# A change to a kernel

A Trainium2 kernel in raw Bass. Each change is traced through the code before it is run; then its result is given, and at the end why.

## The inputs

From the reference program:

~~~python
kernel_name = 'mk_adaln_d2_jaxref_r8_d1f6f8'
~~~

The reference program's inputs, by name, type and shape:

~~~text
L0_attn_x: float32 [16, 512, 128]
L0_attn_in_proj_w: float32 [128, 512]
L0_attn_conv_w: float32 [4, 1, 256]
L0_attn_conv_b: float32 [256]
L0_attn_x_proj_w: float32 [256, 48]
L0_attn_dt_proj_w: float32 [16, 256]
L0_attn_dt_proj_b: float32 [256]
L0_attn_A_log: float32 [256, 16]
L0_attn_D: float32 [256]
L0_attn_out_proj_w: float32 [256, 128]
L0_ffn_gate_w: float32 [8, 128]
L0_ffn_w1: float32 [8, 128, 512]
L0_ffn_b1: float32 [8, 512]
L0_ffn_w2: float32 [8, 512, 128]
L0_ffn_b2: float32 [8, 128]
L0_c: float32 [16, 128]
L0_wmod: float32 [128, 768]
L1_attn_Wq: float32 [128, 16, 64]
L1_attn_Wk: float32 [128, 16, 64]
L1_attn_Wv: float32 [128, 16, 64]
L1_attn_Wo: float32 [16, 64, 128]
L1_attn_proj: float32 [64, 64]
L1_attn_W1: float32 [128, 512]
L1_attn_b1: float32 [512]
L1_attn_W2: float32 [512, 128]
L1_attn_b2: float32 [128]
L1_attn_ln1_g: float32 [128]
L1_attn_ln1_b: float32 [128]
L1_attn_ln2_g: float32 [128]
L1_attn_ln2_b: float32 [128]
L1_ffn_gate_w: float32 [16, 128]
L1_ffn_w1: float32 [16, 64, 128]
L1_ffn_w2: float32 [16, 128, 64]
L1_ffn_sfc1: float32 [256, 128]
L1_ffn_sfc2: float32 [256, 128]
L1_ffn_sfc3: float32 [128, 256]
L1_c: float32 [16, 128]
L1_wmod: float32 [128, 768]
~~~

## The kernel

This version passes the check below. Parts that the changes do not touch are left out, as marked.

~~~python
from contextlib import ExitStack
import concourse.bass as bass
from concourse import mybir
F32 = mybir.dt.float32
F32R = mybir.dt.float32r
BF16 = mybir.dt.bfloat16
U32 = mybir.dt.uint32
ALU = mybir.AluOpType
ACT = mybir.ActivationFunctionType
AX = mybir.AxisListType
RMAX = bass.bass_isa.ReduceOp.max
P = 128
NB, T, D = 16, 512, 128
J = T // P
DI = 256
G = DI // P
NS = 16
# ... lines 18 to 28 left out
SC = 256 // P
EPS_MOD = 1e-5
EPS_ENC = 1e-6
# ... lines 32 to 41 left out
KEEP, KEEP_N = columns([("ident", P), ("iota", E1), ("wv", HD)])
# ... lines 43 to 54 left out
        self.sem, self.per = sem, per
    def __call__(self, batch, n):
        return self.sem, batch * self.per + n
class Chain:
    def __init__(self, eng, signal):
        self.eng, self.step_of, self.n, self.batch = eng, signal, 0, None
# ... lines 61 to 63 left out
    def step(self, ins):
        self.n += 1
        ins.then_inc(self.step_of.sem, 1)
        self.eng.wait_ge(*self.step_of(self.batch, self.n))
# ... lines 68 to 75 left out
        self.sums, self.stats, self.veps, self.rstd, self.xhat, self.turned, self.out = (
            sig(name + "_" + n, 1) for n in ("sums", "stats", "veps", "rstd", "xhat", "turned", "out"))
def hold(eng, passed):
    eng.sem_inc(passed, 1)
def norm_dve(dve, ln, src, it, passed):
    norm_stats(dve, ln, src, it, passed)
    norm_apply(dve, ln, src, it)
# ... lines 83 to 92 left out
def norm_apply(dve, ln, src, it):
    dve.wait_ge(*ln.rstd(it, 1))
    for j in range(J):
        last = dve.tensor_scalar(ln.xh[:, j, :], src[:, j, :], ln.mv[:, j, 0:1], ln.rs[:, j:j + 1],
                                 ALU.subtract, ALU.mult)
    last.then_inc(ln.xhat.sem, 1)
def norm_pool(pool, ln, half, it, passed):
    pool.wait_ge(*ln.stats(it, 1))
    hold(pool, passed)
    pool.tensor_scalar(ln.ve[:, :], ln.mv[:, :, 1], ln.eps, None, ALU.add).then_inc(ln.veps.sem, 1)
    pool.wait_ge(*ln.veps(it, 1))
    pool.tensor_tensor(ln.rs[:, :], ln.ve[:, :], half[:, 0:J], ALU.pow).then_inc(ln.rstd.sem, 1)
def norm_pe(pe, ln, ps, ident, it):
    pe.wait_ge(*ln.xhat(it, 1))
    for j in range(J):
        last = pe.transpose(ps[:, j * P:(j + 1) * P], ln.xh[:, j, :], ident)
    last.then_inc(ln.turned.sem, 1)
# ... lines 110 to 113 left out
def mid(ap, n):
    return ap.unsqueeze(1).to_broadcast([ap.shape[0], n, ap.shape[1]])
def inner(ap, m):
    return ap.unsqueeze(2).to_broadcast([ap.shape[0], ap.shape[1], m])
def adaln_depth2(nc, x, keep, once, one, two, pick16, pickd, out):
    ctx = ExitStack()
    with ctx:
# ... lines 121 to 128 left out
        def sig(name, per):
            return Signal(sem(name), per)
# ... lines 131 to 142 left out
        ident, iota, wv = (keep_sb[:, KEEP[n][0]:KEEP[n][0] + KEEP[n][1]] for n in ("ident", "iota", "wv"))
# ... lines 144 to 150 left out
        banks = [ctx.enter_context(nc.psum_tensor(f"bank{n}", [P, T], F32))[:, :] for n in range(2)]
        pair = ctx.enter_context(nc.psum_tensor("banks23", [P, 2, T], F32))
        banks += [pair[:, n, :] for n in range(2)]
        banks += [ctx.enter_context(nc.psum_tensor(f"bank{n}", [P, T], F32))[:, :] for n in range(4, 8)]
        with ExitStack() as part:
# ... lines 156 to 164 left out
            w_in, c_ready, fold, mods, gates, chain_s, gr_ready, gr_out, done_s, setup_dve = (
                sem(n) for n in ("setup_in", "c_ready", "folded", "mods", "gates", "gate_chain", "gate_rows_ready",
                                 "gate_rows_out", "folds_kept", "setup_dve"))
            with nc.Block() as block:
# ... lines 169 to 182 left out
                def _(act):
                    act.wait_ge(w_in, 32)
                    act.activation(sc[:, :], W("c0", 0, 2 * NB), ACT.Silu).then_inc(c_ready, 1)
# ... lines 186 to 190 left out
                def _(pe):
# ... lines 192 to 210 left out
                    last.then_inc(gates, 1)
                @block.vector
                def _(dve):
# ... lines 214 to 219 left out
                    dve.wait_ge(gates, 1)
# ... lines 221 to 231 left out
        with ExitStack() as part:
# ... lines 233 to 285 left out
            x2 = sb("x2", [P, J, D])
# ... lines 287 to 296 left out
            w_in, a_exp, a_neg, init, passed = (sem(n) for n in ("w1_in", "a_exp", "a_neg", "init1", "passed1"))
# ... lines 298 to 316 left out
            SLOTS = NS + 2
# ... lines 318 to 322 left out
            GATES = 2
# ... lines 324 to 339 left out
            keys = [(f"{name}{m}", done, m + 1) for m in range(2 * J)
# ... lines 341 to 365 left out
            with nc.Block() as block:
                @block.sync
                def _(sp):
# ... lines 369 to 389 left out
                    sp.wait_ge(*x2_out(NB, 0))
                    sp.wait_ge(*h3_out(NB, 0))
                    sp.wait_ge(*kv_out(NB, 0))
                @block.scalar
                def _(act):
# ... lines 395 to 398 left out
                    def modulate1(n):
                        act.wait_ge(*L1.turned(n, 1))
# ... lines 401 to 446 left out
                    def modulate2(b):
                        act.wait_ge(*L2.turned(b, 1))
# ... lines 449 to 454 left out
                    def keep_gates(b):
                        act.wait_ge(*gturn(b, 1))
                        act.wait_ge(*b2ps(b, 0))
                        act.activation(gT[:, :], bank1("gates")[:, 0:P], ACT.Copy).then_inc(gT_ok.sem, 1)
# ... lines 459 to 464 left out
                    def modulate3(b):
                        act.wait_ge(*L3.turned(b, 1))
# ... lines 467 to 544 left out
                def _(pool):
# ... lines 546 to 562 left out
                    def second_residual(b):
# ... lines 564 to 570 left out
                        pool.tensor_tensor(x2[:, :, :], x1[:, :, :], facc[:, :, :], ALU.add).then_inc(x2_ok.sem, 1)
# ... lines 572 to 586 left out
                    def step(a, b, n):
                        for slot in range(END):
                            if b is not None:
                                if slot == 0:
                                    norm_pool(pool, L2, half, b, passed)
                                if slot in PRODS:
                                    add_expert(PRODS[slot], b)
                                if slot == max(PRODS):
                                    second_residual(b)
                                if slot == NORM3:
                                    norm_pool(pool, L3, half, b, passed)
                            if n is not None and slot == NORM1:
                                norm_pool(pool, L1, half, n, passed)
                            if a is not None and slot > 0:
                                add_state(slot - 1, a)
                        if b is not None:
                            largest_key(b)
                    sweep(pool, step)
                @block.tensor
                def _(pe):
# ... lines 607 to 649 left out
                    def gate_logits(b):
# ... lines 651 to 657 left out
                        last.then_inc(logits.sem, 1)
                    def turn_gates(b):
                        pe.wait_ge(*gw(b, 1))
                        free1(pe, "gates", b)
                        pe.transpose(bank1("gates")[:, 0:P], gp[:, :, :].rearrange("p j e -> p (j e)"),
                                     ident).then_inc(gturn.sem, 1)
# ... lines 664 to 766 left out
                def _(dve):
# ... lines 768 to 797 left out
                    def positive(g, n):
# ... lines 799 to 801 left out
                        dve.tensor_scalar(dt[:, g, :], banks[1 - g][:, :], dtb[:, g:g + 1], 0.0,
                                          ALU.add, ALU.max).then_inc(dtmax.sem, 1)
                    def softplus(a):
                        dve.wait_ge(*dtln(a, 1))
                        dve.wait_ge(*dtmax(a, G))
                        dve.tensor_tensor(dt[:, :, :], dt[:, :, :], ax[:, :, :], ALU.add).then_inc(dt_ok.sem, 1)
# ... lines 808 to 816 left out
                    def state(k, a):
                        dve.wait_ge(*u_ok(a, k + 1))
                        dve.wait_ge(*z_ok(a, k))
                        for g in range(G):
                            dve.wait_ge(*dec_ok(a, G * k + g + 1))
                            dve.tensor_tensor_scan(h[:, g, :], dec[:, k % 2, g, :], u[:, g, :], 0.0,
                                                   ALU.mult, ALU.add).then_inc(scan.sem, 1)
# ... lines 824 to 832 left out
                    def first_residual(a):
# ... lines 834 to 836 left out
                        dve.tensor_tensor(ao[:, :, :], bank1("oproj").rearrange("p (j d) -> p j d", j=J),
                                          mid(ga[:, :], J), ALU.mult).then_inc(ao_ok.sem, 1)
                        dve.wait_ge(*ao_ok(a, 1))
                        dve.wait_ge(*r_in(a, 16))
                        dve.tensor_tensor(x1[:, :, :], x1[:, :, :], ao[:, :, :], ALU.add).then_inc(x1_ok.sem, 1)
                    def gates(b):
                        dve.wait_ge(*logits(b, 1))
# ... lines 844 to 878 left out
                    def key_tile(m, b):
# ... lines 880 to 882 left out
                        dve.tensor_reduce(ssq[:, m, :], sq[:, m % 2, :].rearrange("p (h k) -> p h k", h=8),
                                          AX.X, ALU.add).then_inc(ssum.sem, 1)
# ... lines 885 to 888 left out
                        dve.scalar_tensor_tensor(
                            Ek[:, j, s * T:(s + 1) * T].rearrange("p (h k) -> p h k", h=8),
                            inner(ssq[:, m, :], DH), -DIAG, dash, ALU.mult, ALU.add).then_inc(ush.sem, 1)
                    def step(a, b, n):
# ... lines 893 to 933 left out
                        if b is not None:
                            dve.wait_ge(*call(b, 0))
                            dve.tensor_reduce(bmx[:, :], mxs[:, :], AX.X, ALU.max).then_inc(bmx_ok.sem, 1)
# ... lines 937 to 949 left out
        sweep_two(nc, ctx, sem, sig, sbuf, banks, pair, ident, iota, wv, pq, modc, ones, half, mxrun, nmx, two, pickd,
                  gate_rows, x2_dram, h3_dram, kv_dram, out_v)
def sweep_two(nc, ctx, sem, sig, sbuf, banks, pair, ident, iota, wv, pq, modc, ones, half, mxrun, nmx, two, pickd,
              gate_rows, x2_dram, h3_dram, kv_dram, out_v):
    with ExitStack() as part:
# ... lines 955 to 972 left out
        h3 = sb("h3", [P, T])
        h3h = sb("h3h", [P, T], F32R)
        h3l = sb("h3l", [P, T], F32R)
        kvl = sb("kvl", [P, PR * VW + 1])
        sfac = sb("sfac", [P, 1])
        hsum = sb("hsum", [P, 1])
# ... lines 979 to 994 left out
        x2 = sb("x2s", [P, J, D])
        gab = sb("gab", [P, 2, D])
        gg = sb("gg", [P, D])
        gbe = sb("gbe", [P, D])
# ... lines 999 to 1001 left out
        t6 = sb("t6", [P, J, D])
        x3 = sb("x3", [P, J, D])
# ... lines 1004 to 1019 left out
        NX = MC + SC
# ... lines 1021 to 1025 left out
        w_in, init, nmx_ok, passed, w_high, w_low = (
            sem(n) for n in ("w2_in", "init2", "nmx_ok", "passed2", "w_high", "w_low"))
        h3_in, kv_in, x2_in, gab_in, res_out = (sig(n, 16) for n in ("h3_in", "kv_in", "x2_in", "gab_in", "res_out"))
        gab_in.per = 32
        L5, L6, L7 = (Norm(sb, sig, n, e) for n, e in (("n5", EPS_ENC), ("n6", EPS_ENC), ("n7", EPS_MOD)))
        M = 2 * J
        (sf, hsb, vsps, evs_ok, kvb_ok, qps, qd, qsq, qss, qu, qe, qt, qT_ok, num, rd_ok, at_ok, att, aT_ok,
# ... lines 1033 to 1041 stand in the diff
             ("w1ps", FC), ("vb_ok", FC), ("ee_ok", FC), ("em_ok", FC), ("he", FC), ("w2ps", 1), ("gg_ok", 1), ("t6a", 1),
# ... lines 1043 to 1054 stand in the diff
                ringC += [(f"a{t - 3}", aT_ok, t - 2)]
# ... lines 1056 to 1062 stand in the diff
            place = {name: n for n, (name, _, _) in enumerate(uses)}
            def bank(name):
                return banks[first + place[name] % size]
            def free(pe, name, b):
                n = place[name]
                if n >= size:
                    _, done, count = uses[n - size]
                    pe.wait_ge(*done(b, count))
                else:
                    back = max(k for k in range(len(uses)) if k % size == n % size)
                    _, done, _ = uses[back]
                    pe.wait_ge(*done(b, 0))
            return bank, free
        bankC, freeC = make_ring(ringC, 0, 2)
        bankD, freeD = make_ring(ringD, 5, 2)
# ... lines 1078 to 1093 stand in the diff
                sp.dma_start(two_sb[:, :], two).then_inc(w_in, 16)
                sp.dma_start(pick[:, :, :], pickd).then_inc(w_in, 16)
                def load_keys(c):
                    sp.wait_ge(*qd(c, 0))
                    sp.dma_start(h3[:, :], h3_dram[c]).then_inc(h3_in.sem, 16)
                    sp.wait_ge(*kvb_ok(c, 0))
                    sp.dma_start(kvl[:, :], kv_dram[c]).then_inc(kv_in.sem, 16)
                def load_feed(d):
                    sp.wait_ge(*x3_ok(d, 0))
                    sp.dma_start(x2[:, :, :].rearrange("p j d -> p (j d)"), x2_dram[d]).then_inc(x2_in.sem, 16)
# ... lines 1104 to 1115 left out
                with sp.Fori(2, NB - 1) as i:
# ... lines 1117 to 1119 left out
                for d in (NB - 2, NB - 1):
                    load_feed(d)
                    store(d)
                sp.wait_ge(*res_out(NB, 0))
            @block.scalar
            def _(act):
# ... lines 1126 to 1131 left out
                def key_halves(c):
                    act.wait_ge(*h3_in(c, 16))
                    act.wait_ge(*qd(c, 0))
                    act.activation(h3h[:, :], h3[:, :], ACT.Copy).then_inc(h3_high.sem, 1)
# ... lines 1136 to 1142 left out
                def keys(c):
                    act.wait_ge(*kv_in(c, 16))
                    act.wait_ge(*kvb_ok(c, 0))
                    act.activation(sfac[:, :], kvl[:, PR * VW:], ACT.Exp, bias=nmx[:, 0:1]).then_inc(sf.sem, 1)
                    for s in range(2):
                        act.wait_ge(*vsps(c, s + 1))
                        act.activation(evs[:, s * T:(s + 1) * T], bankC(f"vs{s}")[:, :], ACT.Copy,
                                       scale=EPS_FEAT).then_inc(evs_ok.sem, 1)
# ... lines 1151 to 1155 left out
                def keep_quotient(m, c):
                    act.wait_ge(*att(c, m + 1))
                    act.wait_ge(*wo_ok(c, m - 1 if m >= 2 else 0))
                    act.activation(aT[:, m % 2, :], bankC(f"a{m}")[:, :], ACT.Copy).then_inc(aT_ok.sem, 1)
                def first_norm(d):
                    act.wait_ge(*L5.turned(d, 1))
                    act.wait_ge(*w2ps(d, 0))
                    act.activation(o1T[:, :], bankD("turn5")[:, :], ACT.Identity, scale=g1, bias=be1)\
                       .then_inc(L5.out.sem, 1)
                    act.wait_ge(*L5.out(d, 1))
                    act.activation(o1h[:, :], o1T[:, :], ACT.Copy).then_inc(o1_high.sem, 1)
                def elu(f, d):
                    act.wait_ge(*w1ps(d, f + 1))
                    act.wait_ge(*he(d, f - 1 if f >= 2 else 0))
                    act.activation(vb[:, f % 2, :], bankD(f"w{f}")[:, :], ACT.Identity,
                                   bias=b1c[:, f:f + 1]).then_inc(vb_ok.sem, 1)
                    act.wait_ge(*em_ok(d, f + 1))
                    act.activation(ee[:, f % 2, :], ee[:, f % 2, :], ACT.Exp).then_inc(ee_ok.sem, 1)
                def modulate(d):
                    act.wait_ge(*L7.turned(d, 1))
                    act.wait_ge(*xps(d, 0))
                    act.wait_ge(*yps(d, 0))
                    act.activation(hT4[:, :], bankD("turn7")[:, :], ACT.Identity, scale=modc[:, 1, d, 3:4],
                                   bias=modc[:, 1, d, 2:3]).then_inc(L7.out.sem, 1)
                    act.wait_ge(*L7.out(d, 1))
                    act.activation(h4h[:, :], hT4[:, :], ACT.Copy).then_inc(h4_high.sem, 1)
                def gates(d):
                    act.wait_ge(*gd_ok(d, 1))
                    act.activation(gex[:, :], gd[:, :], ACT.Exp).then_inc(gex_ok.sem, 1)
                def keep_dispatch(d):
                    act.wait_ge(*dtp(d, 1))
                    act.wait_ge(*yps(d, 0))
                    act.activation(dT[:, :], bankD("dT")[0:96, :], ACT.Copy).then_inc(dT_ok.sem, 1)
                    act.wait_ge(*d_rem(d, 1))
                    act.activation(dRb[64:96, :], dR[64:96, :], ACT.Copy).then_inc(d_remb.sem, 1)
                def tanh(q, d):
                    act.wait_ge(*xps(d, q + 1))
# ... lines 1193 to 1228 stand in the diff
                pool.memset(kvb[:, :, :], 0.0).then_inc(init, 1)
# ... lines 1230 to 1249 stand in the diff
                        norm_pool(pool, L7, half, d, passed)
                    if c is not None:
                        norm_pool(pool, L5, half, c, passed)
                    if d is not None:
                        pool.wait_ge(*fin(d, 1))
                        pool.wait_ge(*res_out(d, 0))
                        pool.tensor_tensor(ob[:, :, :], x3[:, :, :], fo[:, :, :], ALU.add).then_inc(ob_ok.sem, 1)
                sweep(pool, step)
            @block.tensor
            def _(pe):
                pe.wait_ge(w_in, 32)
                pe.wait_ge(w_low, (SPLIT_N + HD) // T)
                def query(m, c, name):
                    j, s = divmod(m, 2)
                    done = qps if name == "q" else qd
# ... lines 1265 to 1268 left out
                    if m == 0:
                        pe.wait_ge(*h3_low(c, 1))
                    freeC(pe, f"{name}{m}", c)
                    split_product(pe, bankC(f"{name}{m}"), (h3h[:, j * P:(j + 1) * P], h3l[:, j * P:(j + 1) * P]),
                                  w).then_inc(done.sem, 1)
                def value_sums(c):
                    pe.wait_ge(*hsb(c, 1))
                    for s in range(2):
                        freeC(pe, f"vs{s}", c)
                        pe.matmul(bankC(f"vs{s}")[:, :], hsB[:, :], wv[:, s * T:(s + 1) * T],
                                  start=True, stop=True).then_inc(vsps.sem, 1)
                def residual(c):
                    pe.wait_ge(*L5.xhat(c, 0))
                    for j in range(J):
                        pe.matmul(banks[4][:, j * D:(j + 1) * D], h3[:, j * P:(j + 1) * P], ident,
                                  start=(j == 0), stop=False, skip_group_check=True)
                def turn_features(m, c):
                    freeC(pe, f"t{m}", c)
                    pe.wait_ge(*qe(c, m + 1))
                    for k in range(4):
                        last = pe.transpose(bankC(f"t{m}")[:, k * P:(k + 1) * P],
                                            uq[:, m % 2, k * P:(k + 1) * P], ident)
                    last.then_inc(qt.sem, 1)
                def numerators(m, c):
                    s = m % 2
                    pe.wait_ge(*qT_ok(c, m + 1))
                    pe.wait_ge(*kvb_ok(c, 1))
                    pe.wait_ge(*at_ok(c, m))
                    for k in range(4):
                        at_k = (k % 2) * 2 * HW
                        last = pe.matmul(pair[:, k // 2, at_k:at_k + 2 * HW], qT[:, m % 2, k * P:(k + 1) * P],
                                         kvb[:, 4 * s + k, :], start=True, stop=True)
                    last.then_inc(num.sem, 1)
                def turn_quotient(m, c):
# ... lines 1303 to 1307 left out
                    last.then_inc(att.sem, 1)
                def output(m, c):
                    j, s = divmod(m, 2)
                    pe.wait_ge(*aT_ok(c, m + 1))
# ... lines 1312 to 1315 left out
                    last.then_inc(wo_ok.sem, 1)
                def feed_first(f, d):
                    if f == 0:
                        pe.wait_ge(*o1_low(d, 1))
                    freeD(pe, f"w{f}", d)
                    split_product(pe, bankD(f"w{f}"), halves("w1", f * P, P), (o1h[:, :], o1l[:, :]))\
                        .then_inc(w1ps.sem, 1)
                def feed_second(f, d):
                    if f == 0:
# ... lines 1325 to 1327 left out
                        for j in range(J):
                            pe.matmul(banks[7][:, j * D:(j + 1) * D], o1T[:, j * P:(j + 1) * P], ident,
# ... lines 1330 to 1336 left out
                def logits(d):
                    freeD(pe, "lg", d)
                    pe.wait_ge(*L7.out(d, 1))
                    for j in range(J):
                        last = pe.matmul(bankD("lg")[:, j * E1:(j + 1) * E1], hT4[:, j * P:(j + 1) * P], gatew,
                                         start=True, stop=True)
                    last.then_inc(lg_ok.sem, 1)
                def turn_dispatch(d):
                    freeD(pe, "dT", d)
                    pe.wait_ge(*disp_ok(d, 1))
                    for j in range(J):
                        last = pe.transpose(bankD("dT")[0:96, j * P:(j + 1) * P],
                                            disp[:, j, :, :].rearrange("p k e -> p (k e)"), ident)
                    last.then_inc(dtp.sem, 1)
                def hidden(q, d):
                    w = halves("s1", q * P, P) if q < SC else halves("mw1", (q - SC) * P, P)
                    if q == 0:
                        pe.wait_ge(*h4_low(d, 1))
                    freeD(pe, f"x{q}", d)
                    split_product(pe, bankD(f"x{q}"), w, (h4h[:, :], h4l[:, :])).then_inc(xps.sem, 1)
                def factor(q, d):
                    freeD(pe, f"y{q}", d)
                    if q < SC:
                        last = split_product(pe, bankD(f"y{q}"), halves("s2", q * P, P), (h4h[:, :], h4l[:, :]))
                    else:
                        pe.wait_ge(*d_mid(d, 1))
                        pe.wait_ge(*d_low(d, 1))
                        last = pe.matmul(bankD(f"y{q}"), pick[:, q - SC, :], dT[:, :], start=True, stop=True)
                    last.then_inc(yps.sem, 1)
                def down(q, d):
                    w = s3w[:, q, :] if q < SC else mw2[:, q - SC, :]
                    if q == 0:
                        pe.wait_ge(*L6.xhat(d, 1))
                    pe.wait_ge(*hm_ok(d, q + 1))
                    for j in range(J):
                        last = pe.matmul(banks[7][:, j * D:(j + 1) * D], hm[:, q, j * P:(j + 1) * P], w,
# ... lines 1373 to 1405 stand in the diff
                            output(at_slot(slot, 4), c)
                        if d is not None:
                            for f in WF.get(slot, ()):
# ... lines 1409 to 1427 stand in the diff
                sweep(pe, step)
            @block.vector
            def _(dve):
                dve.wait_ge(w_in, 32)
                for n, first in enumerate(range(0, SPLIT_N, T)):
                    dve.wait_ge(w_high, n + 1)
# ... lines 1434 to 1440 left out
                cC, cD = Chain(dve, chainC), Chain(dve, chainD)
                attn = banks[4][:, :].rearrange("p (j d) -> p j d", j=J)
                ffn = banks[7][:, :].rearrange("p (j d) -> p j d", j=J)
                def low_half(low_part, x, high_half, high_ok, low_ok, it):
                    dve.wait_ge(*high_ok(it, 1))
                    dve.tensor_tensor(low_part[:, :], x[:, :], high_half[:, :].bitcast(F32), ALU.subtract)\
# ... lines 1447 to 1453 stand in the diff
                    dash = bankC(f"d{m}")[:, :].rearrange("p (h k) -> p h k", h=8)
                    dve.wait_ge(*qsq(c, m + 1))
                    dve.wait_ge(*qu(c, m))
                    dve.tensor_reduce(qs[:, :], qsqb[:, m % 2, :].rearrange("p (h k) -> p h k", h=8),
                                      AX.X, ALU.add).then_inc(qss.sem, 1)
                    dve.wait_ge(*qd(c, m + 1))
                    cC.step(dve.tensor_reduce(qm[:, :], dash, AX.X, ALU.max))
                    cC.step(dve.scalar_tensor_tensor(nb[:, :], qs[:, :], -DIAG, qm[:, :], ALU.mult, ALU.subtract))
                    dve.wait_ge(*qt(c, m - 1 if m >= 2 else 0))
                    dve.tensor_tensor(uq[:, m % 2, :].rearrange("p (h k) -> p h k", h=8), dash,
                                      inner(nb[:, :], DH), ALU.add).then_inc(qu.sem, 1)
                def keys(c):
                    dve.wait_ge(*sf(c, 1))
                    dve.wait_ge(*evs_ok(c, 2))
                    dve.wait_ge(*num(c, 0))
                    kvw = kvl[:, 0:PR * VW].rearrange("p (r v) -> p r v", r=PR)
                    ev = evs[:, :].rearrange("p (r v) -> p r v", r=PR)
                    for k in range(2):
                        r = slice(k * DH, (k + 1) * DH)
                        dve.scalar_tensor_tensor(kvb[r, :, k * HW:k * HW + DH], kvw[r, :, r], sfac[r, 0:1], ev[r, :, r],
                                                 ALU.mult, ALU.add)
                        last = dve.tensor_scalar(kvb[r, :, k * HW + DH:(k + 1) * HW], kvw[r, :, P:VW], sfac[r, 0:1],
                                                 T * EPS_FEAT, ALU.mult, ALU.add)
                    last.then_inc(kvb_ok.sem, 1)
                def quotient(m, c):
                    dve.wait_ge(*num(c, m + 1))
                    dve.wait_ge(*at_ok(c, m))
                    heads = pair[:, :, 0:4 * HW].rearrange("p b (h k) -> p b h k", h=4)
                    rds = rd[:, :].rearrange("p (b h) -> p b h", b=2)
                    dve.reciprocal(rds, heads[:, :, :, DH]).then_inc(rd_ok.sem, 1)
                    dve.wait_ge(*rd_ok(c, m + 1))
                    dve.wait_ge(*att(c, m - 1 if m >= 2 else 0))
                    dve.tensor_tensor(at[:, m % 2, :].rearrange("p (b h k) -> p b h k", b=2, h=4),
                                      heads[:, :, :, 0:DH], rds.unsqueeze(3).to_broadcast([P, 2, 4, DH]),
                                      ALU.mult).then_inc(at_ok.sem, 1)
                def elu(f, d):
                    if f == 0:
                        dve.wait_ge(*w2ps(d, 0))
                    dve.wait_ge(*vb_ok(d, f + 1))
                    dve.wait_ge(*he(d, f - 1 if f >= 2 else 0))
                    dve.tensor_scalar(ee[:, f % 2, :], vb[:, f % 2, :], 0.0, None, ALU.min).then_inc(em_ok.sem, 1)
                    dve.wait_ge(*ee_ok(d, f + 1))
                    dve.scalar_tensor_tensor(hE[:, f, :], ee[:, f % 2, :], -1.0, vb[:, f % 2, :],
                                             ALU.add, ALU.max).then_inc(he.sem, 1)
                def gates(d):
                    lg = bankD("lg")[:, 0:J * E1].rearrange("p (j e) -> p j e", j=J)
                    dve.wait_ge(*lg_ok(d, 1))
                    hold(dve, passed)
# ... lines 1502 to 1504 left out
                    hold(dve, passed)
# ... lines 1506 to 1511 left out
                    for k, oh in enumerate((oh1, oh2)):
                        cD.step(dve.tensor_tensor(oh[:, :, :], mid(iota[:, 0:E1], J),
                                                  idx[:, :, k:k + 1].to_broadcast([P, J, E1]), ALU.is_equal))
                    dve.wait_ge(*gex_ok(d, 1))
                    cD.step(dve.tensor_scalar(gsum[:, :], gex[:, :], 1.0, None, ALU.add))
# ... lines 1517 to 1521 left out
                    dve.tensor_tensor(disp[:, :, :, 0:E1], oh1[:, :, :].unsqueeze(2).to_broadcast([P, J, 3, E1]),
                                      oh2[:, :, :].unsqueeze(2).to_broadcast([P, J, 3, E1]), ALU.add)\
                       .then_inc(disp_ok.sem, 1)
                def split_dispatch(d):
                    w = bankD("dT")
                    dve.wait_ge(*dT_ok(d, 1))
                    dve.tensor_tensor(dT[32:64, :], w[32:64, :], dT[32:64, :], ALU.subtract).then_inc(d_mid.sem, 1)
                    dve.wait_ge(*d_low(d, 0))
                    dve.tensor_tensor(dR[64:96, :], w[64:96, :], dT[64:96, :], ALU.subtract).then_inc(d_rem.sem, 1)
                    dve.wait_ge(*d_remb(d, 1))
                    dve.tensor_tensor(dT[64:96, :], dR[64:96, :], dRb[64:96, :], ALU.subtract).then_inc(d_low.sem, 1)
                def silu(q, d):
                    dve.wait_ge(*th_ok(d, q + 1))
                    dve.wait_ge(*hm_ok(d, q - 1 if q >= 2 else 0))
                    dve.scalar_tensor_tensor(sl[:, q % 2, :], th[:, q % 2, :], 1.0, bankD(f"x{q}")[:, :],
                                             ALU.add, ALU.mult).then_inc(sl_ok.sem, 1)
                    dve.wait_ge(*sl_ok(d, q + 1))
                    dve.wait_ge(*yps(d, q + 1))
                    if q == 0:
# ... lines 1541 to 1566 stand in the diff
                            if slot == 4:
# ... lines 1568 to 1597 stand in the diff
    import numpy as np
    import concourse.bacc as _bacc
    from concourse.bass_utils import run_bass_kernel_spmd as _run
    A = {k: np.asarray(v) for k, v in inputs.items()}
    def pack(where, width, parts):
        w = np.zeros((P, width), np.float32)
        for name, (first, n) in where.items():
# ... lines 1605 to 1609 left out
    def chunks(a, n):
# ... lines 1611 to 1616 left out
    ident = np.eye(P, dtype=np.float32)
    iota = np.tile(np.arange(E1, dtype=np.float32), (P, 1))
    keep = pack(KEEP, KEEP_N, {"ident": ident, "iota": iota, "wv": A["L1_attn_Wv"]})
    once = pack(ONCE, ONCE_N, {
        "wmod0": A["L0_wmod"], "wmod1": A["L1_wmod"], "c0": A["L0_c"].T, "c1": A["L1_c"].T,
        "wkT": chunks(A["L1_attn_Wk"].reshape(D, HD).T, PR), "wqT": chunks(A["L1_attn_Wq"].reshape(D, HD).T, PR),
# ... lines 1623 to 1631 left out
    one = pack(ONE, ONE_N, {
        "inw": A["L0_attn_in_proj_w"],
        "convw": chunks(A["L0_attn_conv_w"][:, 0, :].T, G), "convb": chunks(A["L0_attn_conv_b"], G),
        "xw": chunks(xw, G), "dtw": (96, A["L0_attn_dt_proj_w"]), "dtb": chunks(A["L0_attn_dt_proj_b"], G),
        "alog": chunks(A["L0_attn_A_log"], G), "dskip": chunks(A["L0_attn_D"], G),
        "outw": chunks(A["L0_attn_out_proj_w"], G), "gate": A["L0_ffn_gate_w"].T,
# ... lines 1638 to 1644 left out
    two = pack(TWO, TWO_N, {
        "wq": A["L1_attn_Wq"], "wo": chunks(A["L1_attn_Wo"].reshape(HD, D), PR), "w1": A["L1_attn_W1"],
        "b1": A["L1_attn_b1"].reshape(FC, P).T, "w2": chunks(A["L1_attn_W2"], FC),
# ... lines 1648 to 1650 left out
        "mw1": A["L1_ffn_w1"].reshape(E1 * HE, D).T, "mw2": chunks(mw2, MC),
# ... lines 1652 to 1664 left out
~~~

## The check

Each version is built for the chip and then run in the instruction-level simulator with its race detector on. The run must end, and the outputs must be finite and agree with the reference within bounds. A version can fail by a data race, a semaphore race, a deadlock, NaN or inf, wrong values, a read of memory that it has not written, or a refusal by the build. The simulator fills memory that was never written with NaN and refuses most reads of bytes that still belong to an earlier tile.

## Change 1, to the kernel above

~~~diff
--- before.py
+++ after.py
@@ -1033,9 +1033,9 @@
          wo_ok, chainC) = (sig(n, p) for n, p in (
              ("sf", 1), ("hsb", 1), ("vsps", 2), ("evs_ok", 2), ("kvb_ok", 1), ("qps", M), ("qd", M), ("qsq", M),
              ("qss", M), ("qu", M), ("qe", M), ("qt", M), ("qT_ok", M), ("num", M), ("rd_ok", M), ("at_ok", M),
-             ("att", M), ("aT_ok", M), ("wo_ok", M), ("chainC", 1 + 2 * M)))
-        h3_high, h3_low, o1_high, o1_low, h4_high, h4_low, d_mid, d_rem, d_remb, d_low = (
-            sig(n, 1) for n in ("h3_high", "h3_low", "o1_high", "o1_low", "h4_high", "h4_low", "d_mid", "d_rem",
+             ("att", M), ("aT_ok", M), ("wo_ok", M), ("chainC", 2 * M)))
+        hsum_ok, h3_high, h3_low, o1_high, o1_low, h4_high, h4_low, d_mid, d_rem, d_remb, d_low = (
+            sig(n, 1) for n in ("hsum_ok", "h3_high", "h3_low", "o1_high", "o1_low", "h4_high", "h4_low", "d_mid", "d_rem",
                                 "d_remb", "d_low"))
         (w1ps, vb_ok, ee_ok, em_ok, he, w2ps, gg_ok, t6a, t6b, x3_ok, lg_ok, gidx, gd_ok, gex_ok, disp_ok, dtp, dT_ok,
          xps, yps, th_ok, sl_ok, hm_ok, mo, fin, ob_ok, chainD) = (sig(n, p) for n, p in (
@@ -1043,12 +1043,10 @@
              ("t6b", 1), ("x3_ok", 1), ("lg_ok", 1), ("gidx", 1), ("gd_ok", 1), ("gex_ok", 1), ("disp_ok", 1),
              ("dtp", 1), ("dT_ok", 1), ("xps", NX), ("yps", NX), ("th_ok", NX), ("sl_ok", NX), ("hm_ok", NX),
              ("mo", 1), ("fin", 1), ("ob_ok", 1), ("chainD", 8)))
-        ringC = []
+        ringC = [("vs0", evs_ok, 1), ("vs1", evs_ok, 2)]
         for t in range(M + 3):
             if t < M:
                 ringC += [(f"q{t}", qsq, t + 1), (f"d{t}", qu, t + 1)]
-            if t == 0:
-                ringC += [("vs0", evs_ok, 1), ("vs1", evs_ok, 2)]
             if 1 <= t <= M:
                 ringC += [(f"t{t - 1}", qT_ok, t)]
             if t >= 3:
@@ -1056,7 +1054,7 @@
         ringD = [("turn5", L5.out, 1)] + [(f"w{f}", vb_ok, f + 1) for f in range(FC)]
         ringD += [("turn7", L7.out, 1), ("lg", gidx, 1)]
         for q in range(NX):
-            if q == 1:
+            if q == SC:
                 ringD += [("dT", d_rem, 1)]
             ringD += [(f"x{q}", sl_ok, q + 1), (f"y{q}", hm_ok, q + 1)]
         def make_ring(uses, first, size):
@@ -1078,16 +1076,19 @@
         SLOTS = M + 4
         def at_slot(slot, lag):
             return slot - lag if 0 <= slot - lag < M else None
-        XQ = {6: (0,), 7: (1,), 8: (2, 3), 9: (4, 5), 10: (6, 7), 11: (8, 9)}
+        XQ = {7: (0, 1), 8: (2, 3), 9: (4, 5), 10: (6, 7), 11: (8, 9)}
         DOWN = {8: (0, 1), 9: (2, 3), 10: (4, 5), 11: (6, 7)}
+        NORM7, GATES, DISPATCH, HALVES = 6, 7, 8, 9
         WF = {1: (0, 1), 2: (2, 3)}
         WD = {2: (0, 1), 3: (2, 3)}
         def sweep(eng, step):
-            step(0, None)
-            step(1, 0)
-            with eng.Fori(2, NB) as i:
-                step(i, i - 1)
-            step(None, NB - 1)
+            step(None, None, 0)
+            step(0, None, 1)
+            step(1, 0, 2)
+            with eng.Fori(2, NB - 1) as i:
+                step(i, i - 1, i + 1)
+            step(NB - 1, NB - 2, None)
+            step(None, NB - 1, None)
         with nc.Block() as block:
             @block.sync
             def _(sp):
@@ -1193,36 +1194,36 @@
                     act.wait_ge(*sl_ok(d, q - 1 if q >= 2 else 0))
                     act.activation(th[:, q % 2, :], bankD(f"x{q}")[:, :], ACT.Tanh, scale=0.5)\
                        .then_inc(th_ok.sem, 1)
-                def step(c, d):
+                def step(c, d, n):
                     for slot in range(SLOTS):
                         chunks = XQ.get(slot, ()) if d is not None else ()
-                        if c is not None and slot == 0:
-                            key_halves(c)
                         if c is not None and slot < M:
                             square(slot, c)
                         if d is not None and slot == 0:
                             first_norm(d)
-                        if c is not None and slot == 0:
-                            keys(c)
-                        if d is not None and slot == 6:
-                            modulate(d)
-                        for q in chunks[:1] if slot > 6 else ():
+                        for q in chunks[:1]:
                             tanh(q, d)
                         if c is not None and slot < M:
                             feature(slot, c)
-                        if d is not None and slot in WF:
-                            for f in WF[slot]:
-                                elu(f, d)
-                        if d is not None and slot == 6:
-                            gates(d)
-                        if d is not None and slot == 7:
+                        if d is not None and slot == DISPATCH:
                             keep_dispatch(d)
-                        for q in chunks[1:] if slot > 6 else chunks:
-                            tanh(q, d)
                         if c is not None and at_slot(slot, 1) is not None:
                             keep_features(at_slot(slot, 1), c)
+                        if d is not None:
+                            for f in WF.get(slot, ()):
+                                elu(f, d)
+                            if slot == NORM7:
+                                modulate(d)
+                            if slot == GATES:
+                                gates(d)
+                        for q in chunks[1:]:
+                            tanh(q, d)
                         if c is not None and at_slot(slot, 3) is not None:
                             keep_quotient(at_slot(slot, 3), c)
+                        if n is not None and slot == HALVES:
+                            key_halves(n)
+                    if n is not None:
+                        keys(n)
                 sweep(act, step)
             @block.gpsimd
             def _(pool):
@@ -1230,20 +1231,20 @@
                 pool.memset(disp[:, :, :, :], 0.0).then_inc(init, 1)
                 pool.tensor_scalar(nmx[:, :], mxrun[:, :], -1.0, None, ALU.mult).then_inc(nmx_ok, 1)
                 pool.wait_ge(w_in, 32)
-                def step(c, d):
+                def step(c, d, n):
                     if d is not None:
                         pool.wait_ge(*gab_in(d, 32))
                         pool.wait_ge(*x3_ok(d, 0))
                         pool.tensor_tensor(gg[:, :], g2, gab[:, 0, :], ALU.mult)
                         pool.tensor_tensor(gbe[:, :], be2, gab[:, 0, :], ALU.mult).then_inc(gg_ok.sem, 1)
+                        pool.wait_ge(*gg_ok(d, 1))
+                        pool.wait_ge(*x2_in(d, 16))
+                        pool.tensor_tensor(x2[:, :, :], x2[:, :, :], mid(gbe[:, :], J), ALU.add).then_inc(t6b.sem, 1)
                         norm_pool(pool, L6, half, d, passed)
-                        pool.wait_ge(*gg_ok(d, 1))
                         pool.wait_ge(*L6.xhat(d, 1))
                         pool.tensor_tensor(t6[:, :, :], L6.xh[:, :, :], mid(gg[:, :], J), ALU.mult).then_inc(t6a.sem, 1)
                         pool.wait_ge(*t6a(d, 1))
-                        pool.tensor_tensor(t6[:, :, :], t6[:, :, :], mid(gbe[:, :], J), ALU.add).then_inc(t6b.sem, 1)
                         pool.wait_ge(*t6b(d, 1))
-                        pool.wait_ge(*x2_in(d, 16))
                         pool.wait_ge(*ob_ok(d, 0))
                         pool.wait_ge(*L7.xhat(d, 0))
                         pool.tensor_tensor(x3[:, :, :], x2[:, :, :], t6[:, :, :], ALU.add).then_inc(x3_ok.sem, 1)
@@ -1373,33 +1374,18 @@
                                          start=(q == 0 and j == 0), stop=(q == NX - 1), skip_group_check=True)
                     if q == NX - 1:
                         last.then_inc(mo.sem, 1)
-                def step(c, d):
+                def step(c, d, n):
                     for slot in range(SLOTS):
                         chunks = XQ.get(slot, ()) if d is not None else ()
-                        if d is not None and slot == 6:
-                            freeD(pe, "turn7", d)
-                            norm_pe(pe, L7, bankD("turn7"), ident, d)
                         if c is not None and slot < M:
                             query(slot, c, "q")
                         if d is not None and slot == 0:
                             freeD(pe, "turn5", d)
                             norm_pe(pe, L5, bankD("turn5"), ident, d)
-                        if slot > 6:
-                            for q in chunks[:1]:
-                                hidden(q, d) if slot != 7 else None
+                        for q in chunks[:1]:
+                            hidden(q, d)
                         if c is not None and slot < M:
                             query(slot, c, "d")
-                        if c is not None and slot == 0:
-                            value_sums(c)
-                        if d is not None and slot == 6:
-                            logits(d)
-                        if d is not None and slot == 7:
-                            turn_dispatch(d)
-                            hidden(chunks[0], d)
-                        for q in chunks[:1]:
-                            if slot == 6:
-                                hidden(q, d)
-                            factor(q, d)
                         if c is not None and slot == 3:
                             residual(c)
                         if c is not None and at_slot(slot, 4) is not None:
@@ -1409,19 +1395,31 @@
                                 feed_first(f, d)
                             for q in DOWN.get(slot, ()):
                                 down(q, d)
+                        if c is not None and at_slot(slot, 1) is not None:
+                            turn_features(at_slot(slot, 1), c)
+                        if d is not None and slot == NORM7:
+                            freeD(pe, "turn7", d)
+                            norm_pe(pe, L7, bankD("turn7"), ident, d)
+                        for q in chunks[:1]:
+                            factor(q, d)
                         for q in chunks[1:]:
                             hidden(q, d)
-                        if c is not None and at_slot(slot, 1) is not None:
-                            turn_features(at_slot(slot, 1), c)
+                        if c is not None and at_slot(slot, 2) is not None:
+                            numerators(at_slot(slot, 2), c)
                         for q in chunks[1:]:
                             factor(q, d)
-                        if c is not None and at_slot(slot, 2) is not None:
-                            numerators(at_slot(slot, 2), c)
                         if d is not None:
                             for f in WD.get(slot, ()):
                                 feed_second(f, d)
                         if c is not None and at_slot(slot, 3) is not None:
                             turn_quotient(at_slot(slot, 3), c)
+                        if d is not None:
+                            if slot == NORM7:
+                                logits(d)
+                            if slot == DISPATCH - 1:
+                                turn_dispatch(d)
+                    if n is not None:
+                        value_sums(n)
                     if d is not None:
                         down(NX - 2, d)
                         down(NX - 1, d)
@@ -1447,7 +1445,9 @@
                        .then_inc(low_ok.sem, 1)
                 def sum_keys(c):
                     dve.wait_ge(*h3_in(c, 16))
-                    cC.step(dve.tensor_reduce(hsum[:, :], h3[:, :], AX.X, ALU.add))
+                    dve.wait_ge(*hsb(c, 0))
+                    dve.tensor_reduce(hsum[:, :], h3[:, :], AX.X, ALU.add).then_inc(hsum_ok.sem, 1)
+                    dve.wait_ge(*hsum_ok(c, 1))
                     dve.wait_ge(*vsps(c, 0))
                     dve.tensor_scalar(hsB[:, :], ones[:, :], hsum[:, 0:1], None, ALU.mult).then_inc(hsb.sem, 1)
                 def exponent(m, c):
@@ -1541,26 +1541,26 @@
                         dve.wait_ge(*mo(d, 0))
                     dve.scalar_tensor_tensor(hm[:, q, :], sl[:, q % 2, :], 0.5, bankD(f"y{q}")[:, :],
                                              ALU.mult, ALU.mult).then_inc(hm_ok.sem, 1)
-                def step(c, d):
+                def step(c, d, n):
                     cC.begin(c)
                     cD.begin(d)
                     for slot in range(SLOTS):
                         chunks = XQ.get(slot, ()) if d is not None else ()
-                        if c is not None and slot == 0:
-                            dve.wait_ge(*qd(c, 0))
-                            low_half(h3l, h3, h3h, h3_high, h3_low, c)
-                            sum_keys(c)
                         if d is not None and slot == 0:
                             dve.wait_ge(*w1ps(d, 0))
                             low_half(o1l, o1T, o1h, o1_high, o1_low, d)
                         if c is not None and slot < M:
                             exponent(slot, c)
-                        if c is not None and slot == 1:
-                            keys(c)
                         if c is not None and slot == SLOTS - 1:
                             dve.wait_ge(*wo_ok(c, M))
                             dve.wait_ge(*L5.turned(c, 0))
                             norm_stats(dve, L5, attn, c, passed)
+                        if d is not None and slot == DISPATCH:
+                            split_dispatch(d)
+                        for q in chunks[:1]:
+                            silu(q, d)
+                        if c is not None and slot == SLOTS - 1:
+                            norm_apply(dve, L5, attn, c)
                         if d is not None:
                             for f in WF.get(slot, ()):
                                 elu(f, d)
@@ -1568,30 +1568,32 @@
                                 dve.wait_ge(*w2ps(d, 1))
                                 dve.wait_ge(*t6a(d, 0))
                                 norm_stats(dve, L6, ffn, d, passed)
-                            if slot == 6:
+                        if c is not None and at_slot(slot, 2) is not None:
+                            quotient(at_slot(slot, 2), c)
+                        for q in chunks[1:]:
+                            silu(q, d)
+                        if d is not None:
+                            if slot == 4:
+                                norm_apply(dve, L6, ffn, d)
+                            if slot == 5:
+                                dve.wait_ge(*x3_ok(d, 1))
+                                dve.wait_ge(*L7.turned(d, 0))
+                                norm_dve(dve, L7, x3, d, passed)
+                            if slot == NORM7:
                                 dve.wait_ge(*yps(d, 0))
                                 low_half(h4l, hT4, h4h, h4_high, h4_low, d)
+                            if slot == GATES:
                                 gates(d)
-                            if slot == 7:
-                                split_dispatch(d)
-                        for q in chunks[:1]:
-                            silu(q, d)
-                        if c is not None and slot == SLOTS - 1:
-                            norm_apply(dve, L5, attn, c)
-                        for q in chunks[1:]:
-                            silu(q, d)
-                        if c is not None and at_slot(slot, 2) is not None:
-                            quotient(at_slot(slot, 2), c)
-                        if d is not None and slot == 4:
-                            norm_apply(dve, L6, ffn, d)
-                        if d is not None and slot == 5:
-                            dve.wait_ge(*x3_ok(d, 1))
-                            dve.wait_ge(*L7.turned(d, 0))
-                            norm_dve(dve, L7, x3, d, passed)
+                        if n is not None and slot == HALVES:
+                            dve.wait_ge(*qd(n, 0))
+                            low_half(h3l, h3, h3h, h3_high, h3_low, n)
+                            sum_keys(n)
                     if d is not None:
                         dve.wait_ge(*mo(d, 1))
                         dve.wait_ge(*ob_ok(d, 0))
                         dve.tensor_tensor(fo[:, :, :], ffn, mid(gab[:, 1, :], J), ALU.mult).then_inc(fin.sem, 1)
+                    if n is not None:
+                        keys(n)
                 sweep(dve, step)
 def kernel(**inputs):
     import ml_dtypes
~~~

### Trace

**1. Hunks, in order.**
- Signals: `chainC` per batch goes from `1 + 2*M` to `2*M`; `hsum_ok` is new.
- `ringC`: `vs0`, `vs1` move to the front (banks 0 and 1).
- `ringD`: `dT` moves from before `x1` to before `x2` (`q == SC`), on banks 5 and 6.
- `XQ` becomes `{7: (0, 1), 8: (2, 3), ...}`. New constants are `NORM7, GATES, DISPATCH, HALVES = 6, 7, 8, 9`. `sweep` gains a third index `n`.
- ACT: `key_halves(n)` in slot 9, `keys(n)` at the end, other calls reordered.
- Pool: `gbe` is added into `x2` in place, and `t6b` counts that add.
- PE: `value_sums(n)` after the slots; `logits` at the end of slot 6, `turn_dispatch` at the end of slot 7, `factor` before the second `hidden`.
- DVE: `hsum` is guarded by `hsum_ok`; `low_half` and `sum_keys` for `n` sit in slot 9; `keys(n)` comes last; `split_dispatch` is in slot 8; `gates` closes slot 7.

**2. Constants.** `M = 2*J = 8`, so `SLOTS = 12`. `SC = 2`. `XQ` lists chunks 0 to 9 and `DOWN` lists 0 to 7, with `NX-2`, `NX-1` after the slots, so `NX = 10`.

**3. Chain count.** Does 16 fit? `sum_keys` no longer calls `cC.step`. `exponent` calls it twice for each of 8 tiles, giving 16, and the printed `quotient` and `keys` call it never. Batch c therefore ends at 16(c+1), as `2*M` says.

**4. `hsum` and `hsB`.** The reduce waits for `hsb(c, 0)`, so the last reader of `hsum` is done. The read waits for `hsum_ok(c, 1)`. `hsB` is rewritten only after `vsps(c, 0)`, when the previous `value_sums` has completed. These orders hold.

**5. `ringC`.** The order is vs0=0, vs1=1, q0=2, d0=3, q1=4, d1=5, t0=6, and so on up to a6=32, a7=33. PE issues q, d, turn_features, turn_quotient in each slot, which matches; numerators use `pair`. For n=1, `vs0` waits on the back entry a6, `aT_ok(1, 0)` = 8, which ACT reaches in its slot 10 of batch 0. `q0` of batch 1 waits for `evs_ok(1, 1)`, produced by ACT `keys(1)` at the end of the previous step. This ring is consistent.

**6. Keys moved a step ahead.** May h3h be overwritten in slot 9? `key_halves(n)` waits for `qd(n, 0)`, all eight d-queries of n-1, the last issued in PE slot 7. PE matmuls complete in program order, per the Trainium skill's TensorE page, so the q-queries and `residual` of slot 3 are finished too. The `h3` reload waits for the same count. DVE `keys(n)` waits for `num(n, 0)`, reached in PE slot 9, before rewriting `kvb`. The SP calls in the loop are left out, so their order cannot be checked.

**7. Pool.** Is the in-place `x2` ordered? It waits for `gg_ok(d, 1)` for `gbe` and `x2_in(d, 16)` for the load. The final add waits for `t6b(d, 1)` and `t6a(d, 1)`. The next load waits for `x3_ok`. The sum x2 + gbe + t6 is the same apart from rounding. All operands are SBUF, legal for Pool.

**8. `ringD` order.** Positions counted from `turn7` = p: lg=p+1, x0=p+2, y0=p+3, x1=p+4, y1=p+5, dT=p+6, x2=p+7, y2=p+8. PE order: slot 6 turn7, lg; slot 7 x0, y0, x1, y1, dT; slot 8 x2, y2. Occupancy order agrees with the ring. The separate question is whether the releases can arrive.

**9. Release of y0, first trip with d.** This is `step(1, 0, 2)`, d=0, slot 7. PE runs `hidden(0, 0)`, whose bank needs `L7.out(0, 1)`, given by ACT `modulate` in slot 6. Later in the slot it calls `factor(0, 0)`, which begins `freeD(pe, f"y{q}", d)`. Entry n - size = p+1 is `("lg", gidx, 1)`, so PE waits for `gidx(0, 1)`, value 1. This distance of two does not depend on `FC`.

**10. Who raises `gidx`?** Its increment is in left-out lines. The name is the release of the `lg` bank, and the only printed reader of `bankD("lg")` is DVE `gates`, after `lg_ok`. ACT's `gates` reads only `gd` and waits for `gd_ok`. Pool cannot access PSUM, as the Trainium skill's PSUM page states. So the release belongs to DVE `gates(d)`.

**11. Where DVE calls `gates(0)`.** By hand, DVE slot 7 with chunks (0, 1):
- `exponent(7, 1)`;
- `for q in chunks[:1]: silu(q, d)`, which is `silu(0, 0)`;
- `quotient(5, 1)`;
- `silu(1, 0)`;
- only then `if slot == GATES: gates(d)`.

Slot 6 calls only `low_half(h4l, ...)` after its norm work; nothing earlier calls `gates(0)`.

**12. Does `silu(0, 0)` need y0?** It waits for `th_ok(0, 1)`, which ACT gives from x0. It issues the `sl` product, waits for `sl_ok(0, 1)`, then `dve.wait_ge(*yps(d, q + 1))`, `yps` >= 1. `yps` is incremented by `factor`, and PE's `factor(0, 0)` has not passed `freeD`. The cycle is: DVE in `silu(0)` waits for PE `yps`; PE waits for `gidx`; `gidx` comes from `gates(0)`, behind `silu(0)` on the same DVE queue. All counts are 0 here, so no earlier batch can satisfy either wait.

**13. Could another order escape it?** Each engine executes its own waits in stream order, and `gates` cannot move ahead of them. In the previous code DVE called `gates(d)` in slot 6 before `silu(0)`, and PE called `logits` before `factor(0)`, so `gidx` could rise. The new position removes that. Even `silu(1)` stands in front of `gates`.

**14. Remaining places.** `dT` before `x2` frees through `sl_ok(d, 2)`, and y2 through `d_rem`; DVE `split_dispatch` in slot 8 precedes `silu(2)`, so this part would advance if slot 7 were passed. The prologue `step(None, None, 0)` and `step(0, None, 1)` contain no y0 use and show no cycle in printed lines. DVE's end wait `mo(d, 1)` needs PE past `value_sums(n)`, whose `hsb` comes from slot 9.

**15. Weighing.** The buffer moves for keys, `hsum` and `x2` are covered by waits. The first fault met is the slot 7 cycle between `freeD(pe, "y0", d)` on `gidx` and `silu(0)` on `yps`, with `gates` behind it. It arises on every schedule in `step(1, 0, 2)`. The one unseen point is the line that increments `gidx`, tied to `gates` by the only `lg` reader. The forecast is a deadlock.

Verdict before the run: it deadlocks (chance of passing: 4 in 100).

### Result

The version deadlocked.

~~~text
DeadlockException: Deadlock detected!
simulate(): machine quiescent with 18 timeline(s) still parked — deadlock:
  Core 0: DVE waits for PE, PE waits for DVE.
  The program has branches, so an instruction said to be still to come may never run.
  Core 0: DVE is stuck at I-9130 (EventSemaphore, just before kernel.py:1542): yps (Sem181) is 0 and must be >= 1. PE I-7349 (Matmult, kernel.py:113) would add 1, but comes 2 instructions after I-7347, where PE is stuck; 39 more instructions would add to it.
  Core 0: PE is stuck at I-7347 (Matmult, kernel.py:111): gidx (Sem174) is 0 and must be >= 1. DVE I-9155 (MaxIndex, kernel.py:1507) would add 1, but comes 19 instructions after I-9130, where DVE is stuck; 3 more instructions would add to it.
  Core 0: 
~~~

## Trying a fix

Step 12 of the trace found this cycle: DVE I-9130 is the `yps` >= 1 wait of `silu(0)`, PE I-7347 the `gidx` >= 1 wait of `factor(0)`. MaxIndex I-9155, 19 instructions behind I-9130, confirms step 10. The repair puts DVE `gates(d)` before slot 7's `silu` calls.

~~~diff
--- before.py
+++ after.py
@@ -1558,4 +1558,6 @@
                         if d is not None and slot == DISPATCH:
                             split_dispatch(d)
+                        if d is not None and slot == GATES:
+                            gates(d)
                         for q in chunks[:1]:
                             silu(q, d)
@@ -1583,6 +1585,4 @@
                                 dve.wait_ge(*yps(d, 0))
                                 low_half(h4l, hT4, h4h, h4_high, h4_low, d)
-                            if slot == GATES:
-                                gates(d)
                         if n is not None and slot == HALVES:
                             dve.wait_ge(*qd(n, 0))
~~~

`gates` then needs `lg_ok` from PE slot 6 and `gex_ok` from ACT slot 7. ACT first passes `feature(7)` and `keep_features(6)`, served by the earlier `exponent(7)` and by PE `turn_features(6)`, which precedes `factor(0)`. So `gidx` rises and `silu(0)` gets its `yps`. No count changes. The risk is a second fault behind this one, in the left-out SP order or the keys moved a step ahead; the printed waits show none. Chance of passing: 82 in 100.

The patched version passed the check.

The run confirms that `gidx` now rises before DVE asks for `yps`, and that no fault hidden behind the first one stops the check; the patched version was not run on a chip. The patch cures the fault and keeps the keys a step ahead, the `x2` sum and the new ring order. It gives up `silu` ahead of `gates` in slot 7: `silu(0)` now stands behind the `gex_ok` wait. The two hunks were tested together. The bodies of ACT `feature` and `keep_features` and part of DVE `gates` are left out, so what the try says serves them rests on lines that are not printed.

## Why change 1 failed

The deciding rule comes from the code: `make_ring` frees a bank by the use two places earlier, so the use that frees it must be able to finish before anything that waits for the bank's next use. Before the change DVE ran `gates(d)` in slot 6, ahead of `silu(0, d)`, so the release of `y0`'s bank could arrive.

Both waits sit in fixed per-engine streams, and the increments lie behind them. A chip would hang (not run).

The trace in hindsight. The forecast was right, and by the real cause. Step 9, the slot 7 order in step 11 and step 12 decided it. Step 11 is wrong about slot 6: DVE does no norm work there (that of `L7` is in slot 5), and besides `low_half` it calls `exponent(6, 1)` and `quotient(4, 1)`. Neither calls `gates(0)`, so the conclusion stands. The ring places recount correctly: 34 uses in `ringC`, with `a6` at 32. The chain total of 16 per batch also holds.

Step 10 rested on left-out lines for who raises `gidx`; the message settles it in favour of DVE. The order of the SP calls in step 6 stays unseen, but the patched version completes with the key moves, which the patch leaves as they were. The trace named no second fault, and the run showed none.

To carry over. When a call is moved within an engine's slot of a software pipeline with a shared PSUM ring, find which bank its increment frees, and check that no earlier wait on that same engine needs the result of the bank's next use, directly or through another engine.
